# Graph layer: normalised typed edge messages summed per node, then GRU update

A Trainium2 kernel in raw Bass, and a series of changes to it. Each change is traced through the code, then its result is given.

Edges are scattered into four type lists in DRAM, and a software pipeline of steps, which includes most of these scatters, runs on all engines, unrolled in the head and tail and by eight inside a `Fori`. GpSimd gathers the endpoint rows of each unit, Vector and Scalar normalise them, Tensor applies the two-layer edge network, and Sync stores the results in `messages`. For each group of 512 nodes Sync loads windows of `messages`, Tensor sums them through selection matrices, and a GRU update fills `n_out`, which Sync stores to `out`. Ring buffers of 2, 4 or 8 slots carry data between engines, and counted semaphores order every hand-over; `uses` gives the count that a slot reaches. If `check_inputs` flags unusual inputs, `general_sums` recomputes the sums one edge column at a time through `node_sums`.

## The inputs

The reference program's inputs, by name, type and shape:

~~~text
x: float32 [100000, 128]
src: int32 [50000]
dst: int32 [50000]
edge_type_4: int32 [50000]
L0_gnn_W1: float32 [4, 256, 128]
L0_gnn_b1: float32 [4, 128]
L0_gnn_W2: float32 [4, 128, 128]
L0_gnn_b2: float32 [4, 128]
L0_gnn_W_ih: float32 [384, 128]
L0_gnn_W_hh: float32 [384, 128]
L0_gnn_b_ih: float32 [384]
L0_gnn_b_hh: float32 [384]
~~~

## The kernel

This version passes the check below. Parts that the changes do not touch are left out, as marked.

~~~python
from contextlib import ExitStack
import concourse.bass as bass
from concourse import mybir
F32 = mybir.dt.float32
F32R = mybir.dt.float32r
I32 = mybir.dt.int32
ALU = mybir.AluOpType
ACT = mybir.ActivationFunctionType
AX_X = mybir.AxisListType.X
P = 128
D = 128
TYPES = 4
TILES = 4
GROUP = TILES * P
HALF = GROUP // 2
WIN = 64
EPS = 1e-5
RSQRT_SEED = 0x5F3759DF
CAP_TILES = 102
CAP = CAP_TILES * P
UNITS = 2 * CAP_TILES
PITCH = 272
ROW = 2 * D + 1
TAG = 2 * D
UNROLL = 8
HEAD = 32
LAG = 20
AHEAD = 7
MARGIN = 10
LEAD = 9
LN_COLS = 32
LN_LINKS = 16
def groups_of(rows):
    return -(-rows // GROUP)
def due(value):
    return not isinstance(value, int) or value > 0
def within(g, count):
    return not isinstance(g, int) or 0 <= g < count
def uses(g, slot, ring, inc):
    return (g - slot) * (inc // ring) + inc
def pipeline(eng, last, loop_end, step):
    for i in range(0, HEAD):
        step(i, i % UNROLL)
    with eng.Fori(HEAD, loop_end - UNROLL + 1, UNROLL) as i:
        for j in range(UNROLL):
            step(i + j, j)
    for i in range(loop_end, last + 1):
        step(i, i % UNROLL)
def gnn_layer(nc, x, edge_rows, dst_cols, dst_flat, types, W1, b1, W2, b2, WihT, WhhT, b_ih, b_hh, out):
    NODES = x.shape[0]
    NG = groups_of(NODES)
    EG = edge_rows.shape[1]
    ECOLS = EG * TILES
    EROWS = ECOLS * P
    SCATTERS = ECOLS // 2
    BOUNDS = 2 * NG
    BP = BOUNDS // 4
    LAST = NG - 1 + LAG + 2
    LOOP_END = (SCATTERS - LEAD) // UNROLL * UNROLL
    CHECKED = (ECOLS - 1 - TILES - MARGIN) // TILES + 1
    JUNK = TYPES * CAP
    lists = nc.dram_tensor("lists", (JUNK + EROWS, 2), I32, kind="Internal").ap()
    DENSE = TYPES * CAP
    MROWS = DENSE + NG * GROUP
    messages = nc.dram_tensor("messages", (MROWS, PITCH), F32, kind="Internal").ap()
    node_sums = nc.dram_tensor("node_sums", (NG * GROUP + P, D), F32, kind="Internal").ap()
    starts_dram = nc.dram_tensor("starts", (P * 16,), I32, kind="Internal").ap()
    ctx = ExitStack()
    with ctx:
        def sb(name, shape, dt=F32):
            return ctx.enter_context(nc.sbuf_tensor(name, shape, dt))
        def sem(name):
            return ctx.enter_context(nc.semaphore(name))
# ... lines 74 to 165 left out
        def borrow(buffer, at, width):
            return buffer.rearrange("p r w -> p (r w)")[:, at:at + width]
# ... lines 168 to 191 left out
        g_spread = borrow(n_e[:], 5 * D, D)
        g_same = borrow(n_e[:], 6 * D, D)
        g_sum = borrow(n_e[:], 7 * D, D)
        g_row_out = borrow(n_xh[:], 0, 260)
        g_row_in = borrow(n_r[:], 0, D)
        g_zero = borrow(n_r[:], D, D)
        gate_word = sb("gate_word", [1, 2])
        g_idx = sb("g_idx", [P, 3], I32)
        g_types = sb("g_types", [P, TYPES])
        g_dst = sb("g_dst", [P, 1])
        g_bn = sb("g_bn", [P, 2, 6])
        g_mv = sb("g_mv", [P, 2, 2])
        g_var = sb("g_var", [P, 2])
        g_power = sb("g_power", [P, 2])
        g_rstd = sb("g_rstd", [P, 2])
        g_shift = sb("g_shift", [P, 2])
        g_tag = sb("g_tag", [P, 1])
        bank = [ctx.enter_context(nc.psum_tensor(f"bank{b}", [P, GROUP], F32)) for b in range(8)]
# ... lines 210 to 307 left out
        N_WEIGHTS = 8
        N_SPLITS = 3
        NODE_TILES = NG * TILES
        LN_LAST = max(UNITS, NG - 1 + LAG - 8)
        LN_END = LN_LAST
        GENERAL_STEP = 14
        block = ctx.enter_context(nc.Block())
        TAIL = NODES - (NG - 1) * GROUP
        parts = [(k, min(P, TAIL - k * P)) for k in range(TILES) if TAIL > k * P]
        def list_rows(q, pair_):
            first = bass.ds((q - pair_) * (P // 2) + 2 * pair_ * CAP, P) if not isinstance(q, int) else \
                slice(q // 2 * P + 2 * pair_ * CAP, q // 2 * P + 2 * pair_ * CAP + P)
            second = bass.ds((q - pair_) * (P // 2) + (2 * pair_ + 1) * CAP, P) if not isinstance(q, int) else \
                slice(q // 2 * P + (2 * pair_ + 1) * CAP, q // 2 * P + (2 * pair_ + 1) * CAP + P)
            return first, second
        def scatters_before(i):
            return min(i + LEAD, LEAD - 2 + 2 * i)
        @block.sync
        def _(sp):
# ... lines 327 to 332 left out
            sp.wait_ge(s_zeroed, 1)
            sp.dma_start(lists[0:TYPES * CAP, :].rearrange("(p c) k -> p (c k)", p=P), zeros).then_inc(s_cleared, 16)
            sp.dma_start(w1[:], W1.rearrange("t (k p) o -> p t k o", p=P)).then_inc(s_weights, 16)
            sp.dma_start(w2[:], W2.rearrange("t p o -> p t o")).then_inc(s_weights, 16)
# ... lines 337 to 339 left out
            sp.dma_start(bhh[:], b_hh).then_inc(s_weights, 16)
            sp.dma_start(b1_cols[:], b1.rearrange("t p -> p t"), allow_slow_non_contiguous=True).then_inc(s_weights, 16)
            sp.dma_start(b2_two[:], b2.rearrange("(a t) o -> a (t o)", a=1).to_broadcast([2, TYPES * D])
                         ).then_inc(s_weights, 16)
            sp.dma_start(last_i, dst_cols[P - 1:P, :].to_broadcast([P, ECOLS])).then_inc(s_last, 16)
            def load_rows(q, m):
                first, second = list_rows(q, m % 2)
                sp.dma_start(rows_now[:, m % UNROLL, 0, :], lists[first, :]).then_inc(l_loaded[m % UNROLL], 16)
                w = q - 2 - LAG + 2
                if within(w, NG) and due(w - 3):
                    sp.wait_ge(n_summed, w - 3)
                sp.dma_start(rows_now[:, m % UNROLL, 1, :], lists[second, :]).then_inc(l_loaded[m % UNROLL], 16)
            def wait_scatters(first, last):
                for u in range(first, last):
                    sp.wait_ge(l_scattered[u % UNROLL], uses(u, u % UNROLL, UNROLL, 32))
            wait_scatters(0, 4)
            load_rows(0, 0)
            load_rows(1, 1)
# ... lines 358 to 360 left out
            def load_x(g, s):
                if isinstance(g, int) and g == NG - 1:
                    for k, rows in parts:
                        sp.dma_start(n_x[0:rows, s, k * D:(k + 1) * D],
                                     x[g * GROUP + k * P:g * GROUP + k * P + rows, :]).then_inc(n_loaded[s], 16)
                else:
                    sp.dma_start(n_x[:, s, :].rearrange("p (k d) -> p k d", k=TILES),
                                 x[bass.ds(g * GROUP, GROUP), :].rearrange("(k p) d -> p k d", p=P)
                                 ).then_inc(n_loaded[s], 16)
            def starts_and_general(i):
                if i == 7:
                    sp.wait_ge(s_starts_i, 1)
                    sp.dma_start(starts_dram.rearrange("(p c) -> p c", p=P), starts_i[:]).then_inc(s_starts_out, 16)
                    sp.wait_ge(s_starts_out, 16)
                    for n in range(2):
                        sp.dma_start(starts_two[:, n, :], starts_dram[4 * n:4 * n + 16 * BP]
                                     .rearrange("(p c) -> p c", p=BP)).then_inc(s_starts_two, 16)
                    sp.dma_start(starts[:], starts_dram[0:4 * BOUNDS].rearrange("(a n) -> a n", a=1)
                                 ).then_inc(s_starts, 16)
                if i == GENERAL_STEP:
                    sp.wait_ge(s_general, 1)
                    with sp.If(sp.value_load(general[:], min_val=0, max_val=1) > 0):
                        sp.wait_ge(g_blank, 1)
                        with sp.Fori(0, NODE_TILES) as n:
                            sp.dma_start(node_sums[bass.ds(n * P, P), :], g_zero).then_inc(g_cleared, 16)
                        sp.dma_start(node_sums[NG * GROUP:NG * GROUP + P, :], g_zero).then_inc(g_cleared, 16)
                        sp.wait_ge(g_scattered, 16 * ECOLS)
                        sp.dma_start(g_row_in, node_sums[0:P, :]).then_inc(g_loaded, 16)
                        with sp.Fori(0, NODE_TILES) as n:
                            sp.wait_ge(g_split, n + 1)
                            sp.dma_start(messages[bass.ds(n * P + DENSE, P), 0:ROW],
                                         g_row_out[:, 0:ROW]).then_inc(g_stored, 16)
                            sp.wait_ge(g_stored, 16 * n + 16)
                            sp.dma_start(g_row_in, node_sums[bass.ds(n * P + P, P), :]).then_inc(g_loaded, 16)
                        sp.wait_ge(g_starts, 1)
                    sp.wait_ge(s_starts, 16)
            def step(i, m):
                g = i - LAG + 9
                if within(g, NG):
                    if due(g - 7):
                        sp.wait_ge(n_xhed, g - 7)
                    load_x(g, (m - LAG + 9) % UNROLL)
                q, s = i - 10, (m - 10) % UNROLL
                if within(q, UNITS):
                    sp.wait_ge(e_low, q + 1)
                    first, second = list_rows(q, m % 2)
                    sp.dma_start(messages[first, 0:ROW], e_msg[:, s, 0, 0:ROW].bitcast(F32)).then_inc(e_stored[s], 16)
                    if within(i + 2, UNITS) and due(i - 5):
                        sp.wait_ge(e_tagged, i - 5)
                    sp.dma_start(messages[second, 0:ROW], e_msg[:, s, 1, 0:ROW].bitcast(F32)).then_inc(e_stored[s], 16)
                elif within(i + 2, UNITS) and due(i - 5):
                    sp.wait_ge(e_tagged, i - 5)
                q = i + 2
                if within(q, UNITS):
                    if isinstance(i, int):
                        known = 4 if i == 0 else min(scatters_before(i - 1), SCATTERS)
                        wait_scatters(known, min(scatters_before(i), SCATTERS))
                    else:
                        u, s = i + LEAD - 1, (m + LEAD - 1) % UNROLL
                        sp.wait_ge(l_scattered[s], uses(u, s, UNROLL, 32))
                    load_rows(q, m + 2)
                if isinstance(i, int):
                    starts_and_general(i)
                g, s = i - LAG - 2, (m - LAG - 2) % 4
                if within(g, NG):
                    sp.wait_ge(n_outed, g + 1)
                    if isinstance(g, int) and g == NG - 1:
                        for k, rows in parts:
                            sp.dma_start(out[g * GROUP + k * P:g * GROUP + k * P + rows, :],
                                         n_out[0:rows, s, k * D:(k + 1) * D]).then_inc(n_stored[s], 16)
                    else:
                        sp.dma_start(out[bass.ds(g * GROUP, GROUP), :].rearrange("(k p) d -> p k d", p=P),
                                     n_out[:, s, :].rearrange("p (k d) -> p k d", k=TILES)
                                     ).then_inc(n_stored[s], 16)
                g, s = i - LAG + 2, (m - LAG + 2) % 4
                if within(g, NG):
                    firsts = nc.values_load_multi_w_load_instructions(
                        starts[0:1, bass.ds(8 * g, 8)], engines=[mybir.EngineType.SP],
                        min_val=0, max_val=MROWS - WIN)[1]
                    if isinstance(g, int):
                        for q in range(0 if g == 0 else min(g + AHEAD, UNITS), min(g + AHEAD + 1, UNITS)):
                            sp.wait_ge(e_stored[q % UNROLL], uses(q, q % UNROLL, UNROLL, 32))
                    else:
                        q, qs = g + AHEAD, (m - LAG + 2 + AHEAD) % UNROLL
                        sp.wait_ge(e_stored[qs], uses(q, qs, UNROLL, 32))
                    if isinstance(i, int) and not within(i + 2, UNITS):
                        sp.wait_ge(n_summed, g - 3)
                    for half in range(2):
                        for t in range(TYPES):
                            at = t % 2 * WIN
                            sp.dma_start(n_win[at:at + WIN, s, 2 * half + t // 2, 0:ROW].bitcast(F32),
                                         messages[bass.ds(firsts[4 * half + t], WIN), 0:ROW]
                                         ).then_inc(n_windowed[s], 16)
            pipeline(sp, LAST, LOOP_END, step)
            for s in range(4):
                last = (NG - 1 - s) // 4 * 4 + s
                extra = 16 * (len(parts) - 1) if last == NG - 1 else 0
                sp.wait_ge(n_stored[s], uses(last, s, 4, 16) + extra)
        @block.gpsimd
        def _(pool):
            G = nc.gpsimd
# ... lines 462 to 468 left out
            G.iota(needed_i[:], pattern=[[P, CHECKED]], base=P, channel_multiplier=0)
            G.memset(g_power[:], -0.5).then_inc(s_iota, 1)
            def stage_records(u, m):
                s = m % UNROLL
                if due(u - 7):
                    pool.wait_ge(l_scattered[s], uses(u - 8, s, UNROLL, 32))
                G.tensor_copy(stage[:, s, :, :], records[:, bass.ds(2 * u, 2), :]).then_inc(l_staged, 1)
            def scatter(u, m):
                s = m % UNROLL
                for k in range(2):
                    G.indirect_dma_start(lists, bass.IndirectOffsetOnAxis(ap=stage[:, s, k, 2:3], axis=0),
                                         stage[:, s, k, 0:2], None).then_inc(l_scattered[s], 16)
            def gather(q, m):
                s = m % UNROLL
                for end in range(2):
                    for t in range(2):
                        G.indirect_dma_start(e_x[:, s, 2 * end + t, :], None, x,
                                             bass.IndirectOffsetOnAxis(ap=rows_now[:, s, t, end:end + 1], axis=0)
                                             ).then_inc(e_gathered[s], 16)
            def transfers_may_start(turn):
                pool.wait_ge(l_gated, turn)
                G.tensor_tensor(gate_word[:, 0:1], g_power[0:1, 0:1], g_power[0:1, 0:1], ALU.add).then_inc(l_gated, 1)
            def general_sums():
                pool.wait_ge(s_general, 1)
                with pool.If(pool.value_load(general[:], min_val=0, max_val=1) > 0):
                    pool.wait_ge(g_cleared, 16 * (NODE_TILES + 1))
                    G.tensor_tensor(gate_word[:, 1:2], g_power[0:1, 0:1], g_power[0:1, 0:1], ALU.add).then_inc(g_gated, 1)
                    with pool.Fori(0, ECOLS) as c:
                        pool.wait_ge(g_indexed, c + 1)
                        pool.wait_ge(g_gated, 3 * c + 1)
                        G.tensor_tensor(gate_word[:, 1:2], g_power[0:1, 0:1], g_power[0:1, 0:1], ALU.add).then_inc(g_gated, 1)
                        for end in range(2):
                            G.indirect_dma_start(g_x[:, end, :], None, x,
                                                 bass.IndirectOffsetOnAxis(ap=g_idx[:, end:end + 1], axis=0)
                                                 ).then_inc(g_xed, 16)
                        G.indirect_dma_start(g_sum, None, node_sums,
                                             bass.IndirectOffsetOnAxis(ap=g_idx[:, 2:3], axis=0)).then_inc(g_fetched, 16)
                        pool.wait_ge(g_vared, c + 1)
                        G.tensor_tensor(g_rstd[:], g_var[:], g_power[:], ALU.pow).then_inc(g_rooted, 1)
                        pool.wait_ge(g_summed, c + 1)
                        pool.wait_ge(g_gated, 3 * c + 2)
                        G.tensor_tensor(gate_word[:, 1:2], g_power[0:1, 0:1], g_power[0:1, 0:1], ALU.add).then_inc(g_gated, 1)
                        G.indirect_dma_start(node_sums, bass.IndirectOffsetOnAxis(ap=g_idx[:, 2:3], axis=0),
                                             g_sum, None).then_inc(g_scattered, 16)
                        pool.wait_ge(g_scattered, 16 * c + 16)
                        pool.wait_ge(g_gated, 3 * c + 3)
                        G.tensor_tensor(gate_word[:, 1:2], g_power[0:1, 0:1], g_power[0:1, 0:1], ALU.add).then_inc(g_gated, 1)
            pool.wait_ge(s_cleared, 16)
            pool.wait_ge(s_spots, 1)
            for u in range(scatters_before(0)):
                stage_records(u, u)
            for u in range(scatters_before(0)):
                pool.wait_ge(l_staged, u + 1)
                scatter(u, u)
            pool.wait_ge(s_iota, 1)
            G.tensor_tensor(gate_word[:, 0:1], g_power[0:1, 0:1], g_power[0:1, 0:1], ALU.add).then_inc(l_gated, 1)
            def step(i, m):
                units = []
                if not isinstance(i, int):
                    units = [(i + LEAD, m + LEAD)]
                else:
                    units = [(u, u) for u in range(scatters_before(i), min(scatters_before(i + 1), SCATTERS))]
                for u, k in units:
                    stage_records(u, k)
                if within(i, UNITS):
                    pool.wait_ge(l_loaded[m % UNROLL], uses(i, m % UNROLL, UNROLL, 32))
                    if due(i - 7):
                        pool.wait_ge(e_normed, i - 7)
                for u, k in units:
                    pool.wait_ge(l_staged, u + 1)
                transfers_may_start(i + 1)
                for u, k in units:
                    scatter(u, k)
                if within(i, UNITS):
                    gather(i, m)
                g, s = i - LAG + 1, (m - LAG + 1) % UNROLL
                if within(g, NG):
                    pool.wait_ge(n_normed, g + 1)
                    if due(g - 3):
                        pool.wait_ge(n_outed, g - 3)
                    G.tensor_tensor(n_xh[:, s % 4, :], n_h[:, s % 2, :], n_x[:, s, :], ALU.add).then_inc(n_xhed, 1)
                if isinstance(i, int) and i == 3:
                    pool.wait_ge(s_rank_i, 1)
                    for b in range(4):
                        for k, table in enumerate((dst_flat[0:EROWS], types[0, :])):
                            G.indirect_dma_start(found[:, k, b, :], None, table.rearrange("(c p) -> c p", p=P),
                                                 bass.IndirectOffsetOnAxis(ap=rank_i[:, b:b + 1], axis=0)
                                                 ).then_inc(s_found, 16)
                if isinstance(i, int) and i == GENERAL_STEP:
                    general_sums()
            pipeline(pool, LAST, LOOP_END, step)
        @block.vector
        def _(dve):
            V = nc.vector
            chain = [0]
            def link(ins):
                chain[0] += 1
                ins.then_inc(s_prep, 1)
                dve.wait_ge(s_prep, chain[0])
            def find_spots():
# ... lines 569 to 579 left out
                link(V.tensor_scalar(ident[:], iota[:, 0:P], part[:], None, ALU.is_equal))
                dve.wait_ge(s_types, 16 * TILES)
                for k in range(TILES):
                    rows = min(P, ECOLS - k * P)
# ... lines 584 to 639 left out
            def find_starts():
                dve.wait_ge(s_found, 16 * 8)
                link(V.tensor_copy(found_f, found))
                link(V.tensor_tensor(smaller, found_f[:, 0], bound[:].unsqueeze(2).to_broadcast([P, 4, P]), ALU.is_lt))
                for t in range(TYPES):
                    link(V.scalar_tensor_tensor(out=mine, in0=found_f[:, 1], scalar=float(t), in1=smaller,
                                                op0=ALU.is_equal, op1=ALU.mult))
                    link(V.tensor_reduce(count[:, :, t:t + 1].rearrange("p b a -> p (b a)"), mine, AX_X, ALU.add))
                    link(V.scalar_tensor_tensor(out=starts_f[:, :, t], in0=base_count[:, :, t], scalar=float(t * CAP),
                                                in1=count[:, :, t], op0=ALU.add, op1=ALU.add))
                V.tensor_copy(starts_i[:], starts_f[:].rearrange("p b t -> p (b t)")).then_inc(s_starts_i, 1)
            def check_inputs():
# ... lines 652 to 656 left out
                for t in range(TYPES):
                    link(V.tensor_scalar(short[:], needed[:], before[:, t, ECOLS:ECOLS + 1], None, ALU.min))
                    for k in range(2):
                        cols = 2 * (4, LEAD - 2)[k]
                        V.tensor_tensor(short[:, k:k + 1], before[:, t, cols:cols + 1], short[:, k:k + 1], ALU.is_lt)
                    cols = 3 * TILES + MARGIN
                    link(V.tensor_tensor(short[:, 2:], before[:, t, cols:cols + TILES * (CHECKED - 3) + 1:TILES],
                                         short[:, 2:], ALU.is_lt))
                    link(V.tensor_tensor(short_all[:], short_all[:], short[:], ALU.add))
                link(V.tensor_reduce(odd[:, 1:2], short_all[:], AX_X, ALU.add))
                totals = before[:, :, ECOLS:ECOLS + 1].rearrange("p t a -> p (t a)")
                link(V.tensor_scalar(odd_some[:, 0:4], totals, float(WIN), None, ALU.is_lt))
                link(V.tensor_scalar(odd_some[:, 4:8], totals, float(CAP - WIN), None, ALU.is_gt))
                link(V.tensor_reduce(odd[:, 2:3], odd_some[:, 0:8], AX_X, ALU.add))
                dve.wait_ge(s_starts_two, 32)
                link(V.tensor_tensor(odd_some[0:BP, :], starts_two[:, 1, :], starts_two[:, 0, :], ALU.subtract))
                link(V.tensor_scalar(odd_some[0:BP, :], odd_some[0:BP, :], float(WIN), None, ALU.is_gt))
                link(V.tensor_reduce(odd[0:BP, 3:4], odd_some[0:BP, :], AX_X, ALU.add))
                link(V.tensor_scalar(limit[:], limit_i[:], float(CAP), float(-WIN), ALU.min, ALU.add))
                limits = limit[:].rearrange("p (b t) -> p b t", t=TYPES)
                late = odd_some[:].rearrange("p (b t) -> p b t", t=TYPES)
# ... lines 678 to 681 left out
                link(V.tensor_reduce(odd[0:BP, 4:5], odd_some[0:BP, :], AX_X, ALU.add))
                V.tensor_reduce(odd_sum[:], odd[:], AX_X, ALU.add).then_inc(s_odd, 1)
                dve.wait_ge(s_odd_summed, 1)
                V.tensor_scalar(general[:], bank[BT[0]][0:1, 0:1], 0.5, None, ALU.is_gt).then_inc(s_general, 1)
            def general_sums():
                dve.wait_ge(s_general, 1)
                with dve.If(dve.value_load(general[:], min_val=0, max_val=1) > 0):
                    V.memset(g_zero, 0.0).then_inc(g_blank, 1)
                    with dve.Fori(0, ECOLS) as c:
                        dve.wait_ge(g_gated, 3 * c + 1)
                        V.tensor_copy(g_idx[:, 0:2], records[:, bass.ds(c, 1), 0:2].rearrange("p a k -> p (a k)"))
                        V.tensor_copy(g_types[:], is_type[:, :, bass.ds(c, 1)].bitcast(F32).rearrange("p t a -> p (t a)"))
                        V.tensor_copy(g_dst[:], dst_f[:, bass.ds(c, 1)])
                        V.tensor_copy(g_idx[:, 2:3], dst_i[:, bass.ds(c, 1)]).then_inc(g_indexed, 1)
                        dve.wait_ge(g_xed, 32 * c + 32)
                        V.bn_stats(g_bn[:, 0, :], g_x[:, 0, :])
# ... lines 698 to 739 left out
                    with dve.Fori(0, NODE_TILES) as n:
                        dve.wait_ge(g_loaded, 16 * n + 16)
                        V.tensor_copy(g_row_out[:, 0:D].bitcast(F32R), g_row_in)
                        V.tensor_copy(g_row_out[:, TAG:ROW], g_tag[:]).then_inc(g_blank, 1)
# ... lines 744 to 753 left out
            def edge_stats(q, m):
                s, r = m % UNROLL, m % 4
                dve.wait_ge(e_gathered[s], uses(q, s, UNROLL, 64))
                for k in range(4):
                    last = V.bn_stats(bn[:, 8 * r + k, :], e_x[:, s, k, :])
                return last
            def node_stats(g, m, r):
                s = m % UNROLL
                tail = isinstance(g, int) and g == NG - 1
                dve.wait_ge(n_loaded[s], uses(g, s, UNROLL, 16) + (16 * (len(parts) - 1) if tail else 0))
                for k in range(TILES):
                    last = V.bn_stats(bn[:, 8 * r + 4 + k, :], n_x[:, s, k * D:(k + 1) * D])
                return last
            def ln_chain(i, m):
# ... lines 768 to 773 left out
                def mark(ins):
                    done[0] += 1
                    ins.then_inc(ln_ops, 1)
                def link(ins):
                    mark(ins)
                    dve.wait_ge(ln_ops, first * (LN_LINKS // 4) + done[0])
                def square(old):
                    link(V.tensor_tensor(root_t[:], old, old, ALU.mult))
                def newton(old, new):
                    link(V.scalar_tensor_tensor(out=root_u[:], in0=root_t[:], scalar=-0.5, in1=var[:],
                                                op0=ALU.mult, op1=ALU.mult))
                    link(V.scalar_tensor_tensor(out=new, in0=root_u[:], scalar=1.5, in1=old, op0=ALU.add, op1=ALU.mult))
                if third == 0:
                    dve.wait_ge(n_stats, min(i, LN_LAST) if isinstance(i, int) else i)
                    halves = bn[:].rearrange("p k (h c) -> p k h c", h=2)
                    mark(V.tensor_tensor(pair[:], halves[:, :, 0, 1:3], halves[:, :, 1, 1:3], ALU.add))
# ... lines 790 to 801 left out
                if third == 2:
                    newton(root2[:], root[:])
                    square(root[:])
                    if due(first - 4):
                        dve.wait_ge(e_normed, first - 4)
                    if due(first - LAG + 5):
                        dve.wait_ge(n_normed, first - LAG + 5)
                    newton(root[:], rstd[:, slot, :])
                    link(V.tensor_tensor(shift[:, slot, :], minus_mean[:], rstd[:, slot, :], ALU.mult))
            def step(i, m):
                g, s = i - LAG - 2, (m - LAG - 2) % 4
                if within(g, NG):
                    dve.wait_ge(n_back, g + 1)
                    dve.wait_ge(n_xhed, g + 1)
                    if due(g - 3):
                        dve.wait_ge(n_stored[s], uses(g - 4, s, 4, 16))
                    V.tensor_tensor(n_out[:, s, :], n_xh[:, s, :], bank[BA][:], ALU.subtract).then_inc(n_outed, 1)
                q, s = i - 10, (m - 10) % UNROLL
                if within(q, UNITS):
                    dve.wait_ge(e_high, q + 1)
                    V.tensor_tensor(e_msg[:, s, :, D:2 * D],
# ... lines 823 to 825 left out
                if within(g, NG):
                    dve.wait_ge(n_windowed[s], uses(g, s, 4, 128))
                    V.tensor_tensor(n_rel[:, s % 2, :].rearrange("p (h k) -> p h k", h=2),
                                    n_win[:, s, :, TAG].bitcast(F32).rearrange("p (h k) -> p h k", h=2),
# ... lines 830 to 832 left out
                    if due(g - 1):
                        dve.wait_ge(n_summed, g - 1)
                    for k in range(4):
                        ins = V.tensor_scalar(n_sel[:, s % 2, k, :], iota[:], n_rel[:, s % 2, k:k + 1], None, ALU.is_equal)
# ... lines 837 to 846 left out
                if within(q, UNITS):
                    if due(q - 7):
                        dve.wait_ge(e_stored[s], uses(q - 8, s, UNROLL, 32))
                    V.tensor_copy(e_msg[:, s, :, TAG].bitcast(F32), rows_now[:, s, :, 1]).then_inc(e_tagged, 1)
                last = None
                if within(i - 1, UNITS):
                    last = edge_stats(i - 1, m - 1)
                g, s = i - LAG + 1, (m - LAG + 1) % UNROLL
                if within(g, NG):
                    dve.wait_ge(n_hhi, g + 1)
                    V.tensor_tensor(n_h_lo[:, s % 2, :], bank[BT[s % 2]][:], n_h_hi[:, s % 2, :].bitcast(F32),
                                    ALU.subtract).then_inc(n_hlo, 1)
                if within(i - LAG + 8, NG):
                    last = node_stats(i - LAG + 8, m - LAG + 8, (m - 1) % 4)
                if last is not None:
                    last.then_inc(n_stats, 1)
                g, s = i - LAG + 1, (m - LAG + 1) % 2
                if within(g, NG):
                    dve.wait_ge(n_ahi, g + 1)
# ... lines 866 to 892 left out
        def _(act):
            A = nc.scalar
# ... lines 895 to 897 left out
            def wait_norm(i, m):
                third = (m - 7) % 4
                act.wait_ge(ln_ops, (i - 7 - third) * (LN_LINKS // 4) + LN_LINKS)
                return (m - 7) % UNROLL // 4, 8 * third
            def normalise_edges(i, m, tiles):
                q, s = i - 7, (m - 7) % UNROLL
                if not within(q, UNITS):
                    return
                slot, col = wait_norm(i, m)
                if 0 in tiles and due(q - 1):
                    act.wait_ge(e_turned, q - 1)
                for k in tiles:
                    last = A.activation(e_h[:, s % 2, k, :], e_x[:, s, k, :], ACT.Relu,
                                        scale=rstd[:, slot, col + k:col + k + 1], bias=shift[:, slot, col + k:col + k + 1])
                if 3 in tiles:
                    last.then_inc(e_normed, 1)
            def normalise_nodes(i, m, tiles):
# ... lines 915 to 918 left out
                if 0 in tiles and due(g - 1):
                    act.wait_ge(n_turned, g - 1)
                    act.wait_ge(n_xhed, g - 1)
                for k in tiles:
                    cols = slice(k * D, (k + 1) * D)
# ... lines 924 to 926 left out
                if 3 in tiles:
                    last.then_inc(n_normed, 1)
            def step(i, m):
                normalise_edges(i, m, (0, 1, 2))
                g, s = i - LAG, (m - LAG) % 2
                if within(g, NG):
                    act.wait_ge(n_gate_r, g + 1)
                    if due(g - 1):
                        act.wait_ge(n_ted, g - 1)
                    A.activation(n_r[:, s, :], bank[BRZ][:], ACT.Sigmoid, bias=bsum[:, 0:1]).then_inc(n_red, 1)
                normalise_edges(i, m, (3,))
                q, s = i - 8, (m - 8) % 2
                if within(q, UNITS):
                    act.wait_ge(e_turned, q + 1)
                    if due(q - 1):
                        act.wait_ge(e_hid, q - 1)
                    A.activation(e_ht[:, s, :], bank[BE0][:], ACT.Copy).then_inc(e_evaced, 1)
                g, s = i - LAG + 1, (m - LAG + 1) % 2
                if within(g, NG):
                    act.wait_ge(n_turned, g + 1)
                    if due(g - 1):
                        act.wait_ge(n_gate_z, g - 1)
                    A.activation(n_h_hi[:, s, :], bank[BT[s]][:], ACT.Copy).then_inc(n_hhi, 1)
                    act.wait_ge(n_summed, g + 1)
                    A.activation(n_a_hi[:, s, :], bank[BA][:], ACT.Copy).then_inc(n_ahi, 1)
                normalise_nodes(i, m, (0,))
                q, s = i - 9, (m - 9) % 2
                if within(q, UNITS):
                    act.wait_ge(e_hid, q + 1)
                    if due(q - 1):
                        act.wait_ge(e_messaged, q - 1)
                    for t in range(2):
                        cols = slice(t * P, (t + 1) * P)
                        kind = 2 * ((m - 9) % 2) + t
                        last = A.activation(e_r[:, s, cols], bank[BE1][:, cols], ACT.Relu, bias=b1_cols[:, kind:kind + 1])
                    last.then_inc(e_relued, 1)
                normalise_nodes(i, m, (1, 2))
                g, s = i - LAG, (m - LAG) % 2
                if within(g, NG):
                    act.wait_ge(n_ued, g + 1)
                    if due(g - 1):
                        act.wait_ge(n_ded, g - 1)
                    A.activation(n_n[:, s, :], n_t[:, s, :], ACT.Tanh, bias=bih[:, 2:3]).then_inc(n_ned, 1)
                    act.wait_ge(n_gate_z, g + 1)
                    if due(g - 1):
                        act.wait_ge(n_eed, g - 1)
                    A.activation(n_zc[:, s, :], bank[BRZ][:], ACT.Sigmoid, bias=bneg[:, 1:2],
                                 scale=-1.0).then_inc(n_zed, 1)
                normalise_nodes(i, m, (3,))
                q, s = i - 9, (m - 9) % UNROLL
                if within(q, UNITS):
                    act.wait_ge(e_messaged, q + 1)
                    act.wait_ge(e_tagged, q + 1)
                    A.activation(e_msg[:, s, :, 0:D], bank[BE1][:, message_part].rearrange("p (t d) -> p t d", t=2),
                                 ACT.Copy).then_inc(e_high, 1)
            pipeline(act, LAST, LOOP_END, step)
        @block.tensor
        def _(pe):
            T = nc.tensor
# ... lines 986 to 989 left out
            for t in range(TYPES):
                pe.wait_ge(s_masks, t + 1)
                T.matmul(bank[t][:, 0:ECOLS], above_r[:], is_type[:, t, :], start=True, stop=True)
                T.matmul(bank[4 + t][:, 0:ECOLS], ones_r[:], is_type[:, t, :], start=True, stop=True).then_inc(s_ranked, 1)
            pe.wait_ge(s_spots, 1)
            pe.wait_ge(s_edges_ready, 1)
            pe.wait_ge(s_gates_ready, 1)
            def product(o, w_hi, w_lo, v_hi, v_lo, start, stop):
                T.matmul(o, w_hi, v_hi, start=start, stop=False)
                T.matmul(o, w_hi, v_lo, start=False, stop=False)
                return T.matmul(o, w_lo, v_hi, start=False, stop=stop)
            def gate(b, row, s, sources):
                cols = slice(row * D, (row + 1) * D)
                for n, source in enumerate(sources):
                    w_hi, w_lo, v_hi, v_lo = {"h": (whh_hi, whh_lo, n_h_hi, n_h_lo),
                                              "a": (wih_hi, wih_lo, n_a_hi, n_a_lo)}[source]
                    last = product(bank[b][:], w_hi[:, cols], w_lo[:, cols], v_hi[:, s, :], v_lo[:, s, :],
                                   n == 0, n == len(sources) - 1)
                return last
            def general_sums():
                pe.wait_ge(s_general, 1)
                with pe.If(pe.value_load(general[:], min_val=0, max_val=1) > 0):
                    with pe.Fori(0, ECOLS) as c:
                        pe.wait_ge(g_normed, c + 1)
                        for k in range(2):
                            last = T.transpose(bank[0][:, k * D:(k + 1) * D], g_h[:, k, :], ident[:])
                        last.then_inc(g_turned, 1)
                        pe.wait_ge(g_spreaded, c + 1)
                        T.transpose(bank[3][:, 0:P], g_spread, ident[:]).then_inc(g_across, 1)
                        pe.wait_ge(g_evaced, c + 1)
                        for t in range(TYPES):
                            cols = slice(t * D, (t + 1) * D)
                            T.matmul(bank[1][:, cols], w1[:, t, 0, :], g_ht[:, 0:D], start=True, stop=False)
                            last = T.matmul(bank[1][:, cols], w1[:, t, 1, :], g_ht[:, D:2 * D], start=False, stop=True)
                        last.then_inc(g_hid, 1)
                        pe.wait_ge(g_relued, c + 1)
                        T.matmul(bank[2][:], ones_r[0:2, :], b2_rows[:], start=True, stop=False)
                        for t in range(TYPES):
                            last = T.matmul(bank[2][:, t * D:(t + 1) * D], g_r[:, t, :], w2[:, t, :],
                                            start=False, stop=t == TYPES - 1)
                        last.then_inc(g_messaged, 1)
                        pe.wait_ge(g_samed, c + 1)
                        pe.wait_ge(g_ops, 5 * c + 5)
                        T.matmul(bank[4][:, 0:D], g_same, g_msg, start=True, stop=True).then_inc(g_added, 1)
            def step(i, m):
                g, s = i - LAG, (m - LAG) % 2
                if within(g, NG):
                    pe.wait_ge(n_hlo, g + 1)
# ... lines 1038 to 1053 left out
                if within(g, NG):
                    pe.wait_ge(n_normed, g + 1)
                    if due(g - 1):
                        pe.wait_ge(n_ded, g - 1)
# ... lines 1058 to 1061 left out
                    if due(g - 2):
                        pe.wait_ge(n_outed, g - 2)
                    elif due(g):
                        pe.wait_ge(n_alo, g)
                    w = (m - LAG + 1) % 4
                    for half in range(2):
                        o = bank[BA][:, half * HALF:(half + 1) * HALF]
                        for n in range(4):
                            k, part_ = 2 * half + n // 2, n % 2
                            last = T.matmul(o, n_win[:, w, k, part_ * D:(part_ + 1) * D], n_sel[:, s, k, :],
                                            start=n == 0, stop=n == 3)
                    last.then_inc(n_summed, 1)
                q, s = i - 9, (m - 9) % 2
                if within(q, UNITS):
# ... lines 1076 to 1102 left out
                if within(g, NG):
# ... lines 1104 to 1106 left out
                    elif due(g):
                        pe.wait_ge(n_outed, g)
                    for k in range(TILES):
                        last = T.transpose(bank[BA][:, k * P:(k + 1) * P], n_e[:, s, k * P:(k + 1) * P], ident[:])
# ... lines 1111 to 1118 left out
def kernel(**inputs):
# ... lines 1120 to 1146 left out
    args = [nc.dram_tensor(f"in_{name}", a.shape, mybir.dt.from_np(a.dtype), kind="ExternalInput").ap()
            for name, a in arrays.items()]
    out = nc.dram_tensor("out_0", arrays["x"].shape, F32, kind="ExternalOutput").ap()
# ... lines 1150 to 1153 left out
~~~

## The check

Each version is built for the chip and then run in the instruction-level simulator with its race detector on. The run must end, and the outputs must be finite and agree with the reference within bounds. A version can fail by a data race (a PSUM bank conflict among them), a semaphore race, a deadlock, NaN or inf, wrong values, a read of memory that it has not written, or a refusal by the build. The simulator fills memory that was never written with NaN and refuses most reads of bytes that still belong to an earlier tile.

## Change 1, to the kernel above

~~~diff
--- before.py
+++ after.py
@@ -421,29 +421,19 @@
                     load_rows(q, m + 2)
                 if isinstance(i, int):
                     starts_and_general(i)
-                g, s = i - LAG - 2, (m - LAG - 2) % 4
-                if within(g, NG):
-                    sp.wait_ge(n_outed, g + 1)
-                    if isinstance(g, int) and g == NG - 1:
-                        for k, rows in parts:
-                            sp.dma_start(out[g * GROUP + k * P:g * GROUP + k * P + rows, :],
-                                         n_out[0:rows, s, k * D:(k + 1) * D]).then_inc(n_stored[s], 16)
-                    else:
-                        sp.dma_start(out[bass.ds(g * GROUP, GROUP), :].rearrange("(k p) d -> p k d", p=P),
-                                     n_out[:, s, :].rearrange("p (k d) -> p k d", k=TILES)
-                                     ).then_inc(n_stored[s], 16)
                 g, s = i - LAG + 2, (m - LAG + 2) % 4
                 if within(g, NG):
                     firsts = nc.values_load_multi_w_load_instructions(
                         starts[0:1, bass.ds(8 * g, 8)], engines=[mybir.EngineType.SP],
-                        min_val=0, max_val=MROWS - WIN)[1]
+                        min_val=0, max_val=MROWS - WIN, skip_runtime_bounds_check_because=
+                        "check_inputs flags any start past its list's last window, and general_sums replaces them all")[1]
                     if isinstance(g, int):
                         for q in range(0 if g == 0 else min(g + AHEAD, UNITS), min(g + AHEAD + 1, UNITS)):
-                            sp.wait_ge(e_stored[q % UNROLL], uses(q, q % UNROLL, UNROLL, 32))
+                            sp.wait_ge(e_stored[q % UNROLL], uses(q, q % UNROLL, UNROLL, 16))
                     else:
                         q, qs = g + AHEAD, (m - LAG + 2 + AHEAD) % UNROLL
-                        sp.wait_ge(e_stored[qs], uses(q, qs, UNROLL, 32))
-                    if isinstance(i, int) and not within(i + 2, UNITS):
+                        sp.wait_ge(e_stored[qs], uses(q, qs, UNROLL, 16))
+                    if isinstance(g, int) and due(g - 3):
                         sp.wait_ge(n_summed, g - 3)
                     for half in range(2):
                         for t in range(TYPES):
@@ -541,12 +531,6 @@
                     scatter(u, k)
                 if within(i, UNITS):
                     gather(i, m)
-                g, s = i - LAG + 1, (m - LAG + 1) % UNROLL
-                if within(g, NG):
-                    pool.wait_ge(n_normed, g + 1)
-                    if due(g - 3):
-                        pool.wait_ge(n_outed, g - 3)
-                    G.tensor_tensor(n_xh[:, s % 4, :], n_h[:, s % 2, :], n_x[:, s, :], ALU.add).then_inc(n_xhed, 1)
                 if isinstance(i, int) and i == 3:
                     pool.wait_ge(s_rank_i, 1)
                     for b in range(4):
@@ -812,7 +796,6 @@
                 g, s = i - LAG - 2, (m - LAG - 2) % 4
                 if within(g, NG):
                     dve.wait_ge(n_back, g + 1)
-                    dve.wait_ge(n_xhed, g + 1)
                     if due(g - 3):
                         dve.wait_ge(n_stored[s], uses(g - 4, s, 4, 16))
                     V.tensor_tensor(n_out[:, s, :], n_xh[:, s, :], bank[BA][:], ALU.subtract).then_inc(n_outed, 1)
@@ -853,6 +836,8 @@
                     last = edge_stats(i - 1, m - 1)
                 g, s = i - LAG + 1, (m - LAG + 1) % UNROLL
                 if within(g, NG):
+                    dve.wait_ge(n_normed, g + 1)
+                    V.tensor_tensor(n_xh[:, s % 4, :], n_h[:, s % 2, :], n_x[:, s, :], ALU.add).then_inc(n_xhed, 1)
                     dve.wait_ge(n_hhi, g + 1)
                     V.tensor_tensor(n_h_lo[:, s % 2, :], bank[BT[s % 2]][:], n_h_hi[:, s % 2, :].bitcast(F32),
                                     ALU.subtract).then_inc(n_hlo, 1)
~~~

The change deletes Sync's `n_out` to `out` stores, halves the `e_stored` thresholds before the window loads, skips their runtime bounds check, alters their `n_summed` wait, and moves the `n_xh` add from GpSimd to Vector. Two things are to be checked: whether `e_stored` at the new count proves both `messages` stores landed, and whether `out` is written and every `n_stored` wait is met.

Each unit is stored by two transfers, `messages[first, 0:ROW]` and `messages[second, 0:ROW]`, both ending in `.then_inc(e_stored[s], 16)`. A slot gains 32 per unit, but the new threshold `uses(q, q % UNROLL, UNROLL, 16)` is `(q - s) * 2 + 16`. Group 0 loads its windows at `i = 18` after waits for `q = 0` to 7, each asking for 16 of 32. The last units of that range were stored only at steps 16 and 17.

Either store alone can supply the 16, and the Trainium skill ("DMA: Bandwidth & Descriptors") adds that two transfers in flight on one semaphore fill each other's count. The wait therefore proves neither store, and the window loads can read `messages` rows that have not landed, on a chip as well. One lap later unit 15 asks for 32, which unit 7 has already supplied.

The deleted block copied `n_out` to `out` and raised `n_stored`. Vector's wait on `n_stored[s]` begins at group 4, step 26, and would stall there; the ambiguous `e_stored` wait stands at step 18 and is met first.

Verdict: it fails with a semaphore race.

Result: the version failed with a semaphore race.

~~~text
SemaphoreRace: SP (I-283) waits for semaphore $184 e_stored6 >= 16, which can be met by SP (I-237) (incremented it to 16) and also by SP (I-239) (incremented it to 32): on hardware the wait may pass after either.
~~~

## Change 2, to the kernel above

~~~diff
--- before.py
+++ after.py
@@ -541,12 +541,6 @@
                     scatter(u, k)
                 if within(i, UNITS):
                     gather(i, m)
-                g, s = i - LAG + 1, (m - LAG + 1) % UNROLL
-                if within(g, NG):
-                    pool.wait_ge(n_normed, g + 1)
-                    if due(g - 3):
-                        pool.wait_ge(n_outed, g - 3)
-                    G.tensor_tensor(n_xh[:, s % 4, :], n_h[:, s % 2, :], n_x[:, s, :], ALU.add).then_inc(n_xhed, 1)
                 if isinstance(i, int) and i == 3:
                     pool.wait_ge(s_rank_i, 1)
                     for b in range(4):
@@ -812,7 +806,6 @@
                 g, s = i - LAG - 2, (m - LAG - 2) % 4
                 if within(g, NG):
                     dve.wait_ge(n_back, g + 1)
-                    dve.wait_ge(n_xhed, g + 1)
                     if due(g - 3):
                         dve.wait_ge(n_stored[s], uses(g - 4, s, 4, 16))
                     V.tensor_tensor(n_out[:, s, :], n_xh[:, s, :], bank[BA][:], ALU.subtract).then_inc(n_outed, 1)
@@ -853,6 +846,8 @@
                     last = edge_stats(i - 1, m - 1)
                 g, s = i - LAG + 1, (m - LAG + 1) % UNROLL
                 if within(g, NG):
+                    dve.wait_ge(n_normed, g + 1)
+                    V.tensor_tensor(n_xh[:, s % 4, :], n_h[:, s % 2, :], n_x[:, s, :], ALU.add).then_inc(n_xhed, 1)
                     dve.wait_ge(n_hhi, g + 1)
                     V.tensor_tensor(n_h_lo[:, s % 2, :], bank[BT[s % 2]][:], n_h_hi[:, s % 2, :].bitcast(F32),
                                     ALU.subtract).then_inc(n_hlo, 1)
~~~

The change moves the add that fills `n_xh` from GpSimd to Vector, placed before the `n_h_lo` subtraction, and drops the waits on `n_outed` and `n_xhed` that ordered it against `n_out`. Two things are to be checked: whether Vector's reads and rewrites of an `n_xh` slot stay ordered without those waits, and whether Vector's wait on `n_normed` can always be met by Scalar.

For group `g` Vector writes `n_xh[:, s % 4, :]` in step `g + LAG - 1` and reads it for `n_out` in step `g + LAG + 2`. The add stands ahead of the `n_h_lo` subtraction in Vector's FIFO queue, so `n_hlo` at `g + 1` covers it. Tensor takes `pe.wait_ge(n_hlo, g + 1)`, and Vector takes `dve.wait_ge(n_back, g + 1)` before it reads the slot together with Tensor's `bank[BA]`.

Group `g + 4` rewrites the slot. One step earlier Vector waited for `n_ahi` at `g + 4`. Scalar raises that after `n_summed` at `g + 4`, which Tensor raises for group `g + 3` after waiting for `n_outed` at `(g + 3) - 2`, that is `g + 1`. The read for `n_out` of group `g` is over.

Scalar normalises group `g` after `act.wait_ge(n_turned, g - 1)` and `act.wait_ge(n_xhed, g - 1)`. The second counts adds through group `g - 2`, which stand two steps earlier in Vector's stream than the new `dve.wait_ge(n_normed, g + 1)`. Neither engine waits for what the other holds back.

Verdict: it passes the check.

Result: the version passed the check.

## Change 3, on top of change 2

~~~diff
--- before.py
+++ after.py
@@ -195,7 +195,7 @@
         g_row_out = borrow(n_xh[:], 0, 260)
         g_row_in = borrow(n_r[:], 0, D)
         g_zero = borrow(n_r[:], D, D)
-        gate_word = sb("gate_word", [1, 2])
+        gate_word = sb("gate_word", [1, 1])
         g_idx = sb("g_idx", [P, 3], I32)
         g_types = sb("g_types", [P, TYPES])
         g_dst = sb("g_dst", [P, 1])
@@ -383,8 +383,8 @@
                         sp.wait_ge(g_blank, 1)
                         with sp.Fori(0, NODE_TILES) as n:
                             sp.dma_start(node_sums[bass.ds(n * P, P), :], g_zero).then_inc(g_cleared, 16)
-                        sp.dma_start(node_sums[NG * GROUP:NG * GROUP + P, :], g_zero).then_inc(g_cleared, 16)
-                        sp.wait_ge(g_scattered, 16 * ECOLS)
+                        sp.dma_start(node_sums[NG * GROUP:NG * GROUP + P, :], g_zero).then_inc(g_scattered, 16)
+                        sp.wait_ge(g_scattered, 16 * ECOLS + 16)
                         sp.dma_start(g_row_in, node_sums[0:P, :]).then_inc(g_loaded, 16)
                         with sp.Fori(0, NODE_TILES) as n:
                             sp.wait_ge(g_split, n + 1)
@@ -487,16 +487,16 @@
                                              ).then_inc(e_gathered[s], 16)
             def transfers_may_start(turn):
                 pool.wait_ge(l_gated, turn)
-                G.tensor_tensor(gate_word[:, 0:1], g_power[0:1, 0:1], g_power[0:1, 0:1], ALU.add).then_inc(l_gated, 1)
+                G.tensor_tensor(gate_word[:], g_power[0:1, 0:1], g_power[0:1, 0:1], ALU.add).then_inc(l_gated, 1)
             def general_sums():
                 pool.wait_ge(s_general, 1)
                 with pool.If(pool.value_load(general[:], min_val=0, max_val=1) > 0):
-                    pool.wait_ge(g_cleared, 16 * (NODE_TILES + 1))
-                    G.tensor_tensor(gate_word[:, 1:2], g_power[0:1, 0:1], g_power[0:1, 0:1], ALU.add).then_inc(g_gated, 1)
+                    pool.wait_ge(g_cleared, 16 * NODE_TILES)
+                    G.tensor_tensor(gate_word[:], g_power[0:1, 0:1], g_power[0:1, 0:1], ALU.add).then_inc(g_gated, 1)
                     with pool.Fori(0, ECOLS) as c:
                         pool.wait_ge(g_indexed, c + 1)
-                        pool.wait_ge(g_gated, 3 * c + 1)
-                        G.tensor_tensor(gate_word[:, 1:2], g_power[0:1, 0:1], g_power[0:1, 0:1], ALU.add).then_inc(g_gated, 1)
+                        pool.wait_ge(g_gated, 2 * c + 1)
+                        G.tensor_tensor(gate_word[:], g_power[0:1, 0:1], g_power[0:1, 0:1], ALU.add).then_inc(g_gated, 1)
                         for end in range(2):
                             G.indirect_dma_start(g_x[:, end, :], None, x,
                                                  bass.IndirectOffsetOnAxis(ap=g_idx[:, end:end + 1], axis=0)
@@ -506,13 +506,11 @@
                         pool.wait_ge(g_vared, c + 1)
                         G.tensor_tensor(g_rstd[:], g_var[:], g_power[:], ALU.pow).then_inc(g_rooted, 1)
                         pool.wait_ge(g_summed, c + 1)
-                        pool.wait_ge(g_gated, 3 * c + 2)
-                        G.tensor_tensor(gate_word[:, 1:2], g_power[0:1, 0:1], g_power[0:1, 0:1], ALU.add).then_inc(g_gated, 1)
+                        pool.wait_ge(g_gated, 2 * c + 2)
+                        G.tensor_tensor(gate_word[:], g_power[0:1, 0:1], g_power[0:1, 0:1], ALU.add).then_inc(g_gated, 1)
                         G.indirect_dma_start(node_sums, bass.IndirectOffsetOnAxis(ap=g_idx[:, 2:3], axis=0),
                                              g_sum, None).then_inc(g_scattered, 16)
-                        pool.wait_ge(g_scattered, 16 * c + 16)
-                        pool.wait_ge(g_gated, 3 * c + 3)
-                        G.tensor_tensor(gate_word[:, 1:2], g_power[0:1, 0:1], g_power[0:1, 0:1], ALU.add).then_inc(g_gated, 1)
+                        pool.wait_ge(g_scattered, 16 * c + 32)
             pool.wait_ge(s_cleared, 16)
             pool.wait_ge(s_spots, 1)
             for u in range(scatters_before(0)):
@@ -521,7 +519,7 @@
                 pool.wait_ge(l_staged, u + 1)
                 scatter(u, u)
             pool.wait_ge(s_iota, 1)
-            G.tensor_tensor(gate_word[:, 0:1], g_power[0:1, 0:1], g_power[0:1, 0:1], ALU.add).then_inc(l_gated, 1)
+            G.tensor_tensor(gate_word[:], g_power[0:1, 0:1], g_power[0:1, 0:1], ALU.add).then_inc(l_gated, 1)
             def step(i, m):
                 units = []
                 if not isinstance(i, int):
@@ -682,7 +680,7 @@
                 with dve.If(dve.value_load(general[:], min_val=0, max_val=1) > 0):
                     V.memset(g_zero, 0.0).then_inc(g_blank, 1)
                     with dve.Fori(0, ECOLS) as c:
-                        dve.wait_ge(g_gated, 3 * c + 1)
+                        dve.wait_ge(g_scattered, 16 * c + 16)
                         V.tensor_copy(g_idx[:, 0:2], records[:, bass.ds(c, 1), 0:2].rearrange("p a k -> p (a k)"))
                         V.tensor_copy(g_types[:], is_type[:, :, bass.ds(c, 1)].bitcast(F32).rearrange("p t a -> p (t a)"))
                         V.tensor_copy(g_dst[:], dst_f[:, bass.ds(c, 1)])
~~~

The change shrinks `gate_word` to one word, removes the third gate of each `general_sums` turn, counts the last zero store of `node_sums` in `g_scattered`, and makes Vector wait on that semaphore. Two things are to be checked: whether `g_scattered` at `16 * c + 16` proves the zero store and all earlier scatters are complete, and whether all writes of the shared `gate_word` stay ordered.

Sync's last zero store now adds 16 to `g_scattered`, and Vector opens turn 0 by waiting for 16. GpSimd's first scatter stands behind `pool.wait_ge(g_indexed, c + 1)`, which Vector raises only after that wait, so the 16 can come from the zero store alone. Scatter `c` brings the count to `16 * c + 32`. GpSimd waits for this before its next turn, so one scatter is in flight at a time, and Vector's turn `c + 1` waits for the same number before rewriting `g_idx`. Sync's `16 * ECOLS + 16` is the zero store plus all scatters; the other zero stores are covered by `g_cleared` at `16 * NODE_TILES`.

The writes of `gate_word[:]` are GpSimd additions at partition 0. `transfers_may_start` waits for its own previous `l_gated` count. In `general_sums` the first write gives `g_gated` 1; turn `c` waits for `2 * c + 1` and `2 * c + 2` and leaves `2 * c + 3`, the next turn's first count. Across the two series no wait orders the step 14 gate before the first write in `general_sums`, which is issued only if `check_inputs` flags unusual inputs; each write stores the same sum of `g_power`.

Verdict: it passes the check.

Result: the version passed the check.

## Change 4, on top of change 3

~~~diff
--- before.py
+++ after.py
@@ -1019,7 +1019,7 @@
                         T.matmul(bank[2][:], ones_r[0:2, :], b2_rows[:], start=True, stop=False)
                         for t in range(TYPES):
                             last = T.matmul(bank[2][:, t * D:(t + 1) * D], g_r[:, t, :], w2[:, t, :],
-                                            start=False, stop=t == TYPES - 1)
+                                            start=False, stop=True)
                         last.then_inc(g_messaged, 1)
                         pe.wait_ge(g_samed, c + 1)
                         pe.wait_ge(g_ops, 5 * c + 5)
~~~

The change sets `stop=True` on each of the four `g_r` by `w2` matmuls into `bank[2]`, where only the last carried it. Two things are to be checked: whether each column block still adds its product to the `b2_rows` product already in `bank[2]`, and whether `g_messaged` is raised only after all four blocks are final.

`bank[2]` is `[P, GROUP]`, 512 fp32 columns, which is one 2 KiB bank. The `ones_r[0:2, :]` by `b2_rows[:]` matmul carries `start=True` and writes all 512 columns, so it clears the written-bits once and sets them for every column. The four products follow with `start=False`, each on its own 128 columns `t * D:(t + 1) * D`. According to the Trainium skill ("PSUM — Partial Sum Buffer") a matmul without the first flag adds where the bit is set, and the last flag has no observable effect: bits stay set until the next first-flag matmul covers that bank. On the chip a `stop=True` at `t = 0` therefore leaves columns 128 to 511 still marked, and each block adds its product exactly once to the bias.

`last.then_inc(g_messaged, 1)` stands after the loop, where `last` is the product of `t = 3`. Matmuls start and complete in program order on Tensor, so when that one completes, the bias matmul and the products of `t = 0` to 2 are also in PSUM. Tensor still raises `g_messaged` once per turn.

Verdict: it passes the check.

Result: the version passed the check.

## Change 5, on top of change 3

~~~diff
--- before.py
+++ after.py
@@ -383,15 +383,14 @@
                         sp.wait_ge(g_blank, 1)
                         with sp.Fori(0, NODE_TILES) as n:
                             sp.dma_start(node_sums[bass.ds(n * P, P), :], g_zero).then_inc(g_cleared, 16)
-                        sp.dma_start(node_sums[NG * GROUP:NG * GROUP + P, :], g_zero).then_inc(g_scattered, 16)
+                        sp.dma_start(node_sums[NG * GROUP:NG * GROUP + 1, :], g_zero[0:1, :]).then_inc(g_scattered, 16)
                         sp.wait_ge(g_scattered, 16 * ECOLS + 16)
-                        sp.dma_start(g_row_in, node_sums[0:P, :]).then_inc(g_loaded, 16)
                         with sp.Fori(0, NODE_TILES) as n:
+                            sp.dma_start(g_row_in, node_sums[bass.ds(n * P, P), :]).then_inc(g_loaded, 16)
                             sp.wait_ge(g_split, n + 1)
                             sp.dma_start(messages[bass.ds(n * P + DENSE, P), 0:ROW],
                                          g_row_out[:, 0:ROW]).then_inc(g_stored, 16)
                             sp.wait_ge(g_stored, 16 * n + 16)
-                            sp.dma_start(g_row_in, node_sums[bass.ds(n * P + P, P), :]).then_inc(g_loaded, 16)
                         sp.wait_ge(g_starts, 1)
                     sp.wait_ge(s_starts, 16)
             def step(i, m):
~~~

The change zeroes one row of `node_sums` past `NG * GROUP` instead of `P` rows, and loads `g_row_in` at the top of each turn instead of ahead for the next. Two things are to be checked: whether every `node_sums` row that is read has been written, and whether each load of `g_row_in` comes after Vector's last read of the previous tile.

The `Fori` over `NODE_TILES` zeroes `P` rows per turn, and `NODE_TILES` is `NG * TILES`, so rows 0 to `NG * GROUP - 1` are written; GpSimd waits for `g_cleared` at `16 * NODE_TILES` before its first fetch. The moved load reads `bass.ds(n * P, P)`, which ends at row `NG * GROUP - 1`. The load at `n * P + P`, which in its last turn read `P` rows past `NG * GROUP`, is gone. GpSimd's fetch goes by destination: for a real edge a node id below `NODES`, hence below `NG * GROUP`, and for a padded edge `NG * GROUP` itself. Row `NG * GROUP`, one past the ids, is still zeroed, and Vector's turn 0 awaits that store through `g_scattered`.

Sync's order is load `n`, `g_split` at `n + 1`, the store of `g_row_out`, `g_stored` at `16 * n + 16`, then load `n + 1`. The `g_split` wait releases a finished `g_row_out`, which Vector builds from `g_row_in`, so the tile has been consumed before it is refilled. Vector asks `g_loaded` for `16 * n + 16`; the `NODE_TILES` loads supply exactly its last count. The first load still follows `g_scattered` at `16 * ECOLS + 16`.

Verdict: it passes the check.

Result: the version passed the check.

## Change 6, on top of change 3

~~~diff
--- before.py
+++ after.py
@@ -492,11 +492,8 @@
                 pool.wait_ge(s_general, 1)
                 with pool.If(pool.value_load(general[:], min_val=0, max_val=1) > 0):
                     pool.wait_ge(g_cleared, 16 * NODE_TILES)
-                    G.tensor_tensor(gate_word[:], g_power[0:1, 0:1], g_power[0:1, 0:1], ALU.add).then_inc(g_gated, 1)
                     with pool.Fori(0, ECOLS) as c:
                         pool.wait_ge(g_indexed, c + 1)
-                        pool.wait_ge(g_gated, 2 * c + 1)
-                        G.tensor_tensor(gate_word[:], g_power[0:1, 0:1], g_power[0:1, 0:1], ALU.add).then_inc(g_gated, 1)
                         for end in range(2):
                             G.indirect_dma_start(g_x[:, end, :], None, x,
                                                  bass.IndirectOffsetOnAxis(ap=g_idx[:, end:end + 1], axis=0)
@@ -506,8 +503,6 @@
                         pool.wait_ge(g_vared, c + 1)
                         G.tensor_tensor(g_rstd[:], g_var[:], g_power[:], ALU.pow).then_inc(g_rooted, 1)
                         pool.wait_ge(g_summed, c + 1)
-                        pool.wait_ge(g_gated, 2 * c + 2)
-                        G.tensor_tensor(gate_word[:], g_power[0:1, 0:1], g_power[0:1, 0:1], ALU.add).then_inc(g_gated, 1)
                         G.indirect_dma_start(node_sums, bass.IndirectOffsetOnAxis(ap=g_idx[:, 2:3], axis=0),
                                              g_sum, None).then_inc(g_scattered, 16)
                         pool.wait_ge(g_scattered, 16 * c + 32)
~~~

The change removes every `gate_word` write and `g_gated` wait from GpSimd's `general_sums`, leaving its indirect DMAs directly behind the waits on `g_indexed` and `g_summed`. Two things are to be checked: whether the gathers and the `g_sum` fetch cannot read `g_idx` before Vector has written it, and whether the scatter into `node_sums` cannot read `g_sum` before Vector has finished it.

Vector fills `g_idx[:, 0:2]` first and `g_idx[:, 2:3]` last, and only the last copy carries `.then_inc(g_indexed, 1)`. Its queue is strict FIFO, so `g_indexed` at `c + 1` covers all three columns. `pool.wait_ge(g_indexed, c + 1)` now stands directly in front of the two gathers and the `g_sum` fetch. A semaphore wait for a DMA happens on the issuing sequencer before dispatch, so no offset is read earlier. The next rewrite of `g_idx` waits for `g_scattered` at `16 * (c + 1) + 16`, the count after scatter `c`.

The scatter of `g_sum` stands directly behind `pool.wait_ge(g_summed, c + 1)`, again on the issuing sequencer, so Vector's sum for turn `c` is in place when descriptors are made. GpSimd then waits for `g_scattered` at `16 * c + 32`: 16 from the zero store and 16 from each of `c + 1` scatters. The next fetch into `g_sum` and its read of `node_sums` thus follow the landed scatter.

The removed additions wrote `gate_word` from `g_power`, neither of which these transfers touch, and the removed `g_gated` waits asked only for those additions' increments. Vector's turn opens on `g_scattered`, which remains.

Verdict: it passes the check.

Result: the version passed the check.

## Change 7, on top of change 3

~~~diff
--- before.py
+++ after.py
@@ -655,7 +655,7 @@
                     link(V.tensor_tensor(short[:, 2:], before[:, t, cols:cols + TILES * (CHECKED - 3) + 1:TILES],
                                          short[:, 2:], ALU.is_lt))
                     link(V.tensor_tensor(short_all[:], short_all[:], short[:], ALU.add))
-                link(V.tensor_reduce(odd[:, 1:2], short_all[:], AX_X, ALU.add))
+                V.tensor_reduce(odd[:, 1:2], short_all[:], AX_X, ALU.add)
                 totals = before[:, :, ECOLS:ECOLS + 1].rearrange("p t a -> p (t a)")
                 link(V.tensor_scalar(odd_some[:, 0:4], totals, float(WIN), None, ALU.is_lt))
                 link(V.tensor_scalar(odd_some[:, 4:8], totals, float(CAP - WIN), None, ALU.is_gt))
~~~

The change issues the `tensor_reduce` of `short_all` into `odd[:, 1:2]` without `link`, so it neither raises `s_prep` nor is followed by a wait. Two things are to be checked: whether the write of `odd[:, 1:2]` is ordered before the final `tensor_reduce` of `odd`, and whether every later `s_prep` wait still matches the increments issued.

The unlinked reduce reads `short_all`, whose last update in the loop is linked, so its input is complete when it issues. It writes only `odd[:, 1:2]`. The next Vector instruction, `link(V.tensor_scalar(odd_some[:, 0:4], ...))`, touches neither `odd` nor `short_all`. Its increment of `s_prep` fires on completion, and Vector's queue is strict FIFO. The Trainium skill ("VectorE: DVE Perf Modes") warns of a stale read between two consecutive Vector instructions with no semaphore between them, and names one intervening Vector instruction as enough to remove it. Here that instruction and the wait behind its link both stand before the read. Seven more printed linked instructions follow, the last being the reduce into `odd[0:BP, 4:5]`, before `V.tensor_reduce(odd_sum[:], odd[:], AX_X, ALU.add)` reads column 1. The other reduces write columns 2, 3 and 4, so column 1 is not overwritten.

`link` does `chain[0] += 1`, attaches one increment of `s_prep` and waits for `chain[0]`, all in the same call. Skipping one call removes one increment and one Python count together. The following link then waits for a number one lower than in the version it starts from, and its own increment supplies that number. Count and threshold stay equal for every later link.

Verdict: it passes the check.

Result: the version passed the check.

## Change 8, on top of change 3

~~~diff
--- before.py
+++ after.py
@@ -343,12 +343,12 @@
                          ).then_inc(s_weights, 16)
             sp.dma_start(last_i, dst_cols[P - 1:P, :].to_broadcast([P, ECOLS])).then_inc(s_last, 16)
             def load_rows(q, m):
-                first, second = list_rows(q, m % 2)
-                sp.dma_start(rows_now[:, m % UNROLL, 0, :], lists[first, :]).then_inc(l_loaded[m % UNROLL], 16)
-                w = q - 2 - LAG + 2
-                if within(w, NG) and due(w - 3):
-                    sp.wait_ge(n_summed, w - 3)
-                sp.dma_start(rows_now[:, m % UNROLL, 1, :], lists[second, :]).then_inc(l_loaded[m % UNROLL], 16)
+                pair_, s = m % 2, m % UNROLL
+                if due(q - 7):
+                    sp.wait_ge(e_tagged, q - 7)
+                first, second = list_rows(q, pair_)
+                sp.dma_start(rows_now[:, s, 0, :], lists[first, :]).then_inc(l_loaded[s], 16)
+                sp.dma_start(rows_now[:, s, 1, :], lists[second, :]).then_inc(l_loaded[s], 16)
             def wait_scatters(first, last):
                 for u in range(first, last):
                     sp.wait_ge(l_scattered[u % UNROLL], uses(u, u % UNROLL, UNROLL, 32))
@@ -383,15 +383,14 @@
                         sp.wait_ge(g_blank, 1)
                         with sp.Fori(0, NODE_TILES) as n:
                             sp.dma_start(node_sums[bass.ds(n * P, P), :], g_zero).then_inc(g_cleared, 16)
-                        sp.dma_start(node_sums[NG * GROUP:NG * GROUP + P, :], g_zero).then_inc(g_scattered, 16)
+                        sp.dma_start(node_sums[NG * GROUP:NG * GROUP + 1, :], g_zero[0:1, :]).then_inc(g_scattered, 16)
                         sp.wait_ge(g_scattered, 16 * ECOLS + 16)
-                        sp.dma_start(g_row_in, node_sums[0:P, :]).then_inc(g_loaded, 16)
                         with sp.Fori(0, NODE_TILES) as n:
+                            sp.dma_start(g_row_in, node_sums[bass.ds(n * P, P), :]).then_inc(g_loaded, 16)
                             sp.wait_ge(g_split, n + 1)
                             sp.dma_start(messages[bass.ds(n * P + DENSE, P), 0:ROW],
                                          g_row_out[:, 0:ROW]).then_inc(g_stored, 16)
                             sp.wait_ge(g_stored, 16 * n + 16)
-                            sp.dma_start(g_row_in, node_sums[bass.ds(n * P + P, P), :]).then_inc(g_loaded, 16)
                         sp.wait_ge(g_starts, 1)
                     sp.wait_ge(s_starts, 16)
             def step(i, m):
~~~

The change makes `load_rows` wait on `e_tagged` and no longer on `n_summed`, zeroes one `node_sums` row past `NG * GROUP`, and loads `g_row_in` at the top of each turn. Two things are to be checked: whether every `node_sums` row that is read has been written, and whether Tensor has finished with an `n_win` slot before the window loads refill it.

Zero stores over `NODE_TILES` turns write rows 0 to `NG * GROUP - 1` of `node_sums`, and one more store writes row `NG * GROUP`. Sync's load `bass.ds(n * P, P)` ends at row `NG * GROUP - 1`; the load that ran `P` rows further is gone. GpSimd fetches by destination: for a real edge a node id below `NODES`, which is at most `NG * GROUP`, and for a padded edge `NG * GROUP` itself. Each reload of `g_row_in` still follows `g_split` and `g_stored` of the tile before.

A window load for group `g` at step `g + LAG - 2` refills slot `g % 4`, last used by group `g - 4`. Earlier in that step Sync stores `out` for `i - LAG - 2`, which is `g - 4`, behind `n_outed` at `g - 3`. Before raising that count, Vector had passed `n_ahi` at `g - 3`; Scalar raises this after `n_summed` at `g - 3`. Tensor's sums over the slot are therefore complete, in head, loop and tail.

The new wait in `load_rows` adds no stall: with `q = i + 2`, `q - 7` is `i - 5`, the `e_tagged` count that the step has already waited for.

Verdict: it passes the check.

Result: the version passed the check.
